# A change to a kernel

A Trainium2 kernel in raw Bass. Each change is traced through the code before it is run; then its result is given, and at the end why.

## The inputs

From the reference program:

~~~python
kernel_name = 'mk_decoder_preln_d1_seqx_r8_b1de40'
~~~

The reference program's inputs, by name, type and shape:

~~~text
x: float32 [4, 256, 256]
ctx_2048: float32 [4, 256, 256]
L0_attn_w_attn: float32 [256, 384]
L0_attn_w_proj: float32 [256, 256]
L0_attn_norm_w: float32 [256]
L0_xattn_q_w: float32 [256, 256]
L0_xattn_q_b: float32 [256]
L0_xattn_k_w: float32 [256, 256]
L0_xattn_k_b: float32 [256]
L0_xattn_v_w: float32 [256, 256]
L0_xattn_v_b: float32 [256]
L0_xattn_k_img_w: float32 [256, 256]
L0_xattn_k_img_b: float32 [256]
L0_xattn_v_img_w: float32 [256, 256]
L0_xattn_v_img_b: float32 [256]
L0_xattn_o_w: float32 [256, 256]
L0_xattn_o_b: float32 [256]
L0_xattn_norm_q_w: float32 [256]
L0_xattn_norm_k_w: float32 [256]
L0_xattn_norm_k_img_w: float32 [256]
L0_ffn_gate_weight: float32 [8, 256]
L0_ffn_gate_up_weights: float32 [8, 352, 256]
L0_ffn_down_weights: float32 [8, 256, 176]
L0_ffn_shared_gate_up: float32 [704, 256]
L0_ffn_shared_down: float32 [256, 352]
~~~

## The kernel

This version passes the check below. Parts that the changes do not touch are left out, as marked.

~~~python
from contextlib import ExitStack
import concourse.bass as bass
from concourse import mybir
ALU = mybir.AluOpType
ACT = mybir.ActivationFunctionType
AX = mybir.AxisListType
F32 = mybir.dt.float32
F32R = mybir.dt.float32r
BF16 = mybir.dt.bfloat16
U32 = mybir.dt.uint32
P = 128
B, S, D = 4, 256, 256
TT = S // P
KC = D // P
NH, HD, NKV = 16, 16, 4
GQ = NH // NKV
QKV = D + 2 * NKV * HD
E, F, FS = 8, 176, 352
FT = E * F + FS
NCH = -(-FT // P)
FLAST = FT - (NCH - 1) * P
NEC = E * F // P
# ... lines 23 to 27 left out
VW = 32
Q_BIAS, K_BIAS, V_BIAS, O_BIAS, Q_NORM, K_NORM, A_NORM = range(7)
class Signal:
    def __init__(self, sem, per):
        self.sem, self.per = sem, per
    def __call__(self, it, k):
        return self.sem, it * self.per + k
class Ring:
    def __init__(self, banks, ready, uses, wrap=True):
        self.banks, self.ready_sem, self.total = banks, ready, len(uses)
        self.place, last = {}, [None] * len(banks)
        for i, (key, reader) in enumerate(uses):
            b = i % len(banks)
            self.place[key] = [i, b, last[b]]
            last[b] = reader
        for key, reader in uses[:len(banks)]:
            if self.place[key][2] is None and wrap:
                self.place[key][2] = last[self.place[key][1]] + (-1,)
    def bank(self, key):
        return self.banks[self.place[key][1]]
    def ready(self, it, key):
        return self.ready_sem, it * self.total + self.place[key][0] + 1
    def wait_free(self, pe, it, key):
        if self.place[key][2] is None:
            return
        signal, k, *before = self.place[key][2]
        if before:
            if isinstance(it, int) and it == 0:
                return
            k -= signal.per
        pe.wait_ge(*signal(it, k))
# ... lines 59 to 78 stand in the diff
assert all(plan.count("F") == NCH + LAG for plan in PLAN.values()) and PLAN["vector"].count("r") == NR
HEAD = ["ln0s", "ln0n", "ctx", "ln0_T", "qkv", "self_split"]
ATTN = [st for st in PLAN["tensor"] if st[-1] not in "F+-"]
CHUNKS = [NCH - 1] + list(range(NEC, NCH - 1)) + list(range(NEC))
def build(nc, a):
# ... lines 84 to 87 left out
    with ExitStack() as ctx:
        def sb(name, shape, dt=F32):
            return ctx.enter_context(nc.sbuf_tensor(name, shape, dt))
        def sem(name):
            return ctx.enter_context(nc.semaphore(name))
# ... lines 93 to 95 left out
        wp = [sb("wp_" + s, [P, KC, D], F32R) for s in "hl"]
        wq = [sb("wq_" + s, [P, KC, D], F32R) for s in "hl"]
        wkv = [sb("wkv_" + s, [P, KC, 2 * D], F32R) for s in "hl"]
        wo = [sb("wo_" + s, [P, KC, D], F32R) for s in "hl"]
        wg = [sb("wg_" + s, [P, KC, GW], F32R) for s in "hl"]
        wu = [sb("wu_" + s, [P, KC, FT], F32R) for s in "hl"]
        wd = [sb("wd_" + s, [P, NCH, D], F32R) for s in "hl"]
        STAGE = 896
        stage = sb("stage", [P, 2, STAGE])
        rows = sb("rows", [P, 7, D])
        rope_c = sb("rope_c", [P, TT, HD])
        rope_s = sb("rope_s", [P, TT, HD])
        ident = sb("ident", [P, P])
# ... lines 109 to 116 left out
        x_in, x1, x2 = (sb(n, [P, TT, D]) for n in ("x_in", "x1", "x2"))
        xn = sb("xn", [P, TT, D])
        xT = [sb("xT_" + s, [P, KC, S], F32R) for s in "hl"]
        fT = [sb("fT_" + s, [P, KC, S], F32R) for s in "hl"]
        ctxT = sb("ctxT", [P, KC, S])
        cT = [sb("cT_" + s, [P, KC, S], F32R) for s in "hl"]
# ... lines 123 to 130 stand in the diff
        QT = sb("QT", [P, NH, S], BF16)
        KT_s = sb("KT_s", [P, NKV, S], BF16)
        KT_x = sb("KT_x", [P, NH, S], BF16)
        V_s = sb("V_s", [P, TT, NKV, VW])
        V_x = sb("V_x", [P, TT, NH, VW])
        mx = sb("mx", [P, NH, 3])
        nmx, nmr = sb("nmx", [P, TT, NH]), sb("nmr", [P, TT, NH])
# ... lines 138 to 144 stand in the diff
        cpT = stage[0:3 * E, 0, 2 * S:2 * S + P].bitcast(BF16)
        flat = stage[:].rearrange("p a n -> p (a n)")
        cb = flat[:, 3 * S:7 * S].rearrange("p (n s) -> p n s", n=2)
        act_p = [sb("act_" + s, [P, 2, S], F32R) for s in "hl"]
        gt = sb("gt", [P, 6, TT, E])
# ... lines 150 to 152 left out
        bank = [ctx.enter_context(nc.psum_tensor(f"bank{i}", [P, 512], F32)) for i in range(8)]
# ... lines 154 to 159 left out
        ln_stats, ln_mv, ln_ve, ln_rstd, xn_ready, xh_ready, xl_ready = (
            [sig(f"ln{k}_{n}", 1) for k in range(3)] for n in ("stats", "mv", "ve", "rstd", "xn_ready", "high_ready", "low_ready"))
        rope_parts, rot_ready, v_self, v_ctx = sig("rope_parts", TT), sig("rot_ready", TT), sig("v_self", TT), sig("v_ctx", TT)
        high_ready, rest_ready, middle_ready, low_ready = ({w: sig(f"{w}_{n}_ready", TT) for w in ("q", "k", "ck", "xq")}
                                                           for n in ("high", "rest", "middle", "low"))
        QT_ready, KTs_ready, KTx_ready = sig("QT_ready", 8), sig("KTs_ready", 1), sig("KTx_ready", 4)
        RMS = ["ctx_kv", "self_proj", "xq"]
# ... lines 167 to 169 left out
        exp_ready, oT_ready = sig("exp_ready", 2 * NH), sig("oT_ready", 8)
        rden_ready, y_ready, yh_ready, yl_ready = sig("rden_ready", 4), sig("y_ready", 4), sig("yh_ready", 2), sig("yl_ready", 2)
        res_ready, x1_ready, x2_ready = sig("res_ready", 2), sig("x1_ready", 1), sig("x2_ready", 1)
        tanh_ready, fa_ready, fb_ready = (sig(n, NCH) for n in ("tanh_ready", "fa_ready", "fb_ready"))
        fc_ready, cb_ready = sig("fc_ready", NEC), sig("cb_ready", (NEC + 1) // 2)
        ah_ready, al_ready, down_done = (sig(n, NCH) for n in ("ah_ready", "al_ready", "down_done"))
        lgT_ready, gate_step, gate_exp = sig("lgT_ready", 1), sig("gate_step", 14), sig("gate_exp", 1)
        cp_ready, cpT_ready, x3_ready, out_done = sig("cp_ready", 1), sig("cpT_ready", 1), sig("x3_ready", 1), sig("out_done", 16)
        g_readers = {"ln1_T": [(xl_ready[1], 1)], "ctx_kv": [(v_ctx, t + 1) for t in range(TT)],
# ... lines 179 to 186 stand in the diff
                for g in range(4):
                    g_readers[f"{name}{kind}{g}"] = [(signal, k * NH + 4 * g + j + 1) for j in range(4)]
        G = T = Ring(bank[0:4], sem("g_ready"), [((st, i), r) for st in ATTN for i, r in enumerate(g_readers.get(st, ()))])
        O = Ring([bank[4]], sem("pv_ready"),
# ... lines 191 to 197 stand in the diff
            if n == 1:
                f_uses.append((("router", 1), (gate_step, 2)))
            if n == 3:
                f_uses.append((("router", 2), (cpT_ready, 1)))
            if c < NEC and c % 2 == 0:
                f_uses.append((("cb", c // 2), (cb_ready, c // 2 + 1)))
        FR = Ring([bank[5], bank[6]], sem("f_ready"), f_uses, wrap=False)
        pieces = [(by_row_chunk("w_attn"), wqkv[0][:], wqkv[1][:]),
                  (by_row_chunk("k_img_w"), wkv[0][:, :, 0:D], wkv[1][:, :, 0:D]),
                  (by_row_chunk("v_img_w"), wkv[0][:, :, D:], wkv[1][:, :, D:]),
# ... lines 208 to 214 left out
                    pieces.append((a[name][c * P:(c + 1) * P, s0:s1].unsqueeze(1), w[0][:, c:c + 1, s0:s1], w[1][:, c:c + 1, s0:s1]))
        for c0 in range(0, NCH - 1, 3):
            c1 = min(c0 + 3, NCH - 1)
            pieces.append((a["wd"][c0 * P:c1 * P, :].rearrange("(c p) n -> p c n", p=P), wd[0][:, c0:c1], wd[1][:, c0:c1]))
# ... lines 219 to 225 stand in the diff
        def staged(n):
            rows_, c, w = pieces[n][1].shape
            assert c * w <= STAGE
            return stage[0:rows_, n % 2, 0:c * w].rearrange("p (c n) -> p c n", c=c)
# ... lines 230 to 232 left out
        CUT = {"q": (lambda t: heads(rot[:, t, 0:NH * HD]), stack, NH, QPOS),
               "k": (lambda t: heads(rot[:, t, NH * HD:]), stack_k, NKV, KPOS),
               "ck": (lambda t: heads(kn[:, t]), stack, NH, KPOS),
               "xq": (lambda t: heads(res[:, t]), stack, NH, QPOS)}
        def blocks(which, t):
            return CUT[which][1][:, t].rearrange("p h (r c) -> p h r c", c=HD)
        def cut_rest(e, engine, which, it):
            src, _, nh, (hpos, mpos, lpos) = CUT[which]
            for t in range(TT):
                e.wait_ge(*high_ready[which](it, t + 1))
                engine.tensor_tensor(src(t), src(t), blocks(which, t)[:, :, hpos][:, :, 0], ALU.subtract).then_inc(rest_ready[which].sem, 1)
            for t in range(TT):
                e.wait_ge(*middle_ready[which](it, t + 1))
                engine.tensor_tensor(blocks(which, t)[:, :, lpos], src(t), blocks(which, t)[:, :, mpos][:, :, 0], ALU.subtract)\
                    .then_inc(low_ready[which].sem, 1)
        def two(ap):
            return ap.rearrange("p (c n) -> p c n", c=2)
        def first(it):
            return isinstance(it, int) and it == 0
        def run(plan, it, steps, ffn_steps, attn=True, ffn=True, head=True, after=None):
            for i, st in enumerate(plan):
                name = st.rstrip("0123456789+-")
                if name == "F":
                    if ffn and ffn_steps:
                        ffn_steps(it - 1, plan[:i].count("F"))
# ... lines 258 to 273 left out
        def program(e, plan, steps, ffn_steps, after=None):
# ... lines 275 to 284 left out
        block = ctx.enter_context(nc.Block())
        @block.sync
        def _(sp):
# ... lines 288 to 293 left out
            for dst, name in ((ident, "ident"), (rope_c, "rope_c"), (rope_s, "rope_s"), (identb, "identb")):
# ... lines 295 to 310 left out
        def _(e):
            A = nc.scalar
            def weight(n):
                e.wait_ge(w_loaded[n % 2], 16 * (n // 2 + 1))
                A.copy(pieces[n][1], staged(n)).then_inc(wh_ready, 1)
            def context_high(it):
                e.wait_ge(*ctx_loaded(it, 16))
                A.copy(cT[0][:], ctxT[:]).then_inc(ch_ready.sem, 1)
            def x_load(it):
                e.wait_ge(*x1_ready(it - 1, 1))
                e.dma_start(x_in[:], x_v[it]).then_inc(x_loaded.sem, 16)
            def ctx_load(it):
# ... lines 323 to 325 left out
            def ln(k):
                ring = (H, G, R)[k]
                def step(it):
                    e.wait_ge(*ring.ready(it, (f"ln{k}_T", 0)))
                    dst = fT[0] if k == 2 else xT[0]
                    A.copy(dst[:], two(ring.bank((f"ln{k}_T", 0))[:])).then_inc(xh_ready[k].sem, 1)
                return step
            def cut(which, it, source_ready):
                src, _, nh, (hpos, mpos, _) = CUT[which]
                e.wait_ge(*source_ready)
                for t in range(TT):
                    A.copy(blocks(which, t)[:, :, hpos], src(t).unsqueeze(2).to_broadcast([P, nh, 3, HD])).then_inc(high_ready[which].sem, 1)
                for t in range(TT):
                    e.wait_ge(*rest_ready[which](it, t + 1))
# ... lines 340 to 350 stand in the diff
            def sumsq(st, src, ready):
                r = RMS.index(st)
                def step(it):
                    e.wait_ge(*ready(it))
                    for t in range(TT):
                        ins = A.activation(rot2[:, t, 0:D // 2].bitcast(BF16), src(t), ACT.Square, scale=D ** -0.5, accum_out=ssq[:, r, t:t + 1])
                    ins.then_inc(ssq_ready.sem, 1)
                return step
            def exps(kind, width):
                st = kind + "_attn"
                def step(it, g):
                    for j in range(4):
                        key = (f"{st}{g}", j)
                        n = 4 * g + j + (NH if kind == "x" else 0)
                        e.wait_ge(*T.ready(it, key))
                        groups = max((n - PSLOTS) // 4 + 1, 0)
                        e.wait_ge(O.ready_sem, it * O.total + groups)
                        A.activation(prob[:, n % PSLOTS, 0:width], T.bank(key)[:, 0:width], ACT.Exp, scale=HD ** -0.5)\
                            .then_inc(exp_ready.sem, 1)
                return step
            def place_maxima(k):
                def step(it):
                    e.wait_ge(*nmT_ready(it, k + 1))
                    for r in range(3):
# ... lines 375 to 384 stand in the diff
                     "ctx_split": ctx_split, "x_split": x_split,
                     "ctx_kv": sumsq("ctx_kv", lambda t: kn[:, t], lambda it: raw_ready(it, 1)),
                     "xq": sumsq("xq", lambda t: res[:, t], lambda it: raw_ready(it, 2)),
                     "self_proj": sumsq("self_proj", lambda t: G.bank(pb)[:, t * D:(t + 1) * D], lambda it: G.ready(it, pb)),
                     "self_nm": place_maxima(0), "x_nm": place_maxima(1), "self_attn": exps("self", S + P), "x_attn": exps("x", 2 * S), "self_y": y_high("self"), "x_y": y_high("x")}
            def ffn(it, n):
                if n < NCH:
                    r = P if CHUNKS[n] < NCH - 1 else FLAST
                    e.wait_ge(*FR.ready(it, ("gu", n)))
                    if n >= 2:
                        e.wait_ge(*al_ready(it, n - 1))
                    A.activation(act[0:r, n % 2], FR.bank(("gu", n))[0:r, 0:S], ACT.Tanh, scale=0.5).then_inc(tanh_ready.sem, 1)
                if n == 2:
                    e.wait_ge(*gate_step(it, 2))
                    A.activation(gt[:, 1], gt[:, 0], ACT.Exp).then_inc(gate_exp.sem, 1)
                if n < NCH and CHUNKS[n] < NEC and CHUNKS[n] % 2 == 0:
                    j = CHUNKS[n] // 2
                    e.wait_ge(*FR.ready(it, ("cb", j)))
                    if j >= 2:
                        e.wait_ge(*fc_ready(it, 2 * (j - 1)))
                    w = 2 * S if CHUNKS[n] + 1 < NEC else S
                    A.copy(cb[:, j % 2, 0:w], FR.bank(("cb", j))[:, 0:w]).then_inc(cb_ready.sem, 1)
                if 1 <= n <= NCH:
                    m = n - 1
                    c = CHUNKS[m]
                    r = P if c < NCH - 1 else FLAST
                    e.wait_ge(*(fc_ready(it, c + 1) if c < NEC else fb_ready(it, m + 1)))
                    if m >= 2:
                        e.wait_ge(*down_done(it, m - 1))
                    A.copy(act_p[0][0:r, m % 2], act[0:r, m % 2]).then_inc(ah_ready.sem, 1)
            weight(0)
            program(e, PLAN["scalar"], steps, ffn, lambda st: [weight(n) for n in W_AFTER.get(st, ())])
        @block.gpsimd
        def _(e):
            L = nc.gpsimd
            def weight(n):
                e.wait_ge(wh_ready, n + 1)
                L.tensor_tensor(pieces[n][2], staged(n), pieces[n][1], ALU.subtract).then_inc(wl_ready, 1)
            def context_low(it):
                e.wait_ge(*ch_ready(it, 1))
                L.tensor_tensor(cT[1][:], ctxT[:], cT[0][:], ALU.subtract).then_inc(cl_ready.sem, 1)
            def ln(k):
                def step(it):
                    e.wait_ge(*ln_mv[k](it, 1))
                    L.tensor_tensor(ve[:], mv[:, :, 1], eps[:, 0], ALU.add).then_inc(ln_ve[k].sem, 1)
                    e.wait_ge(*ln_ve[k](it, 1))
                    L.tensor_tensor(rstd[:], ve[:], neghalf[:], ALU.pow).then_inc(ln_rstd[k].sem, 1)
                return step
            def rms(st):
                r = RMS.index(st)
                def step(it):
                    e.wait_ge(*ssq_ready(it, r + 1))
                    L.tensor_tensor(ms[:, r], ssq[:, r], eps[:, 1], ALU.add).then_inc(ms_ready.sem, 1)
                    e.wait_ge(*ms_ready(it, r + 1))
# ... lines 439 to 445 stand in the diff
                    r = P if CHUNKS[m] < NCH - 1 else FLAST
                    e.wait_ge(*ah_ready(it, m + 1))
                    L.tensor_tensor(act_p[1][0:r, m % 2], act[0:r, m % 2], act_p[0][0:r, m % 2], ALU.subtract).then_inc(al_ready.sem, 1)
            L.memset(eps[:, 0], LN_EPS)
            L.memset(eps[:, 1], RMS_EPS)
            L.memset(neghalf[:], -0.5).then_inc(pool_const, 1)
# ... lines 452 to 455 left out
        def _(e):
# ... lines 457 to 475 left out
            def ln(k):
                src = (x_in, x1, x2)[k]
                def step(it):
                    e.wait_ge(*ln_rstd[k](it, 1))
                    for t in range(TT):
                        ins = V.tensor_scalar(xn[:, t], src[:, t], mv[:, t, 0:1], rstd[:, t:t + 1], ALU.subtract, ALU.mult)
                    ins.then_inc(xn_ready[k].sem, 1)
                return step
            def ln_low(k):
                ring = (H, G, R)[k]
                def step(it):
                    key = (f"ln{k}_T", 0)
                    e.wait_ge(*xh_ready[k](it, 1))
                    hl = fT if k == 2 else xT
                    V.tensor_tensor(hl[1][:], two(ring.bank(key)[:]), hl[0][:], ALU.subtract).then_inc(xl_ready[k].sem, 1)
                return step
            def qkv(it):
                pair = lambda ap, n: ap.rearrange("p (h c j) -> p h c j", c=HD // 2, j=2)
                n = NH + NKV
                for t in range(TT):
                    key = ("qkv", t)
                    e.wait_ge(*H.ready(it, key))
                    ps = H.bank(key)
                    qk = pair(ps[:, 0:n * HD], n)
                    cs = rope_c[:, t].rearrange("p (c j) -> p c j", j=2)
                    sn = rope_s[:, t].rearrange("p (c j) -> p c j", j=2)
                    V.tensor_tensor(heads(rot[:, t]), heads(ps[:, 0:n * HD]), rope_c[:, t].unsqueeze(1).to_broadcast([P, n, HD]), ALU.mult)
# ... lines 503 to 506 left out
                    V.tensor_copy(V_s[:, t, :, 0:HD], heads(ps[:, n * HD:QKV])).then_inc(v_self.sem, 1)
                    e.wait_ge(*rope_parts(it, t + 1))
                    V.tensor_tensor(rot[:, t], rot[:, t], rot2[:, t], ALU.add).then_inc(rot_ready.sem, 1)
            def ctx_kv(it):
                for t in range(TT):
                    key = ("ctx_kv", t)
                    e.wait_ge(*G.ready(it, key))
                    ps = G.bank(key)
                    ins = V.tensor_tensor(kn[:, t], ps[:, 0:D], rows[:, K_BIAS], ALU.add)
                    if t == TT - 1:
                        ins.then_inc(raw_ready.sem, 1)
                    V.tensor_tensor(V_x[:, t, :, 0:HD], heads(ps[:, D:]), heads(rows[:, V_BIAS]), ALU.add).then_inc(v_ctx.sem, 1)
            def norm(st, buf, row):
                r = RMS.index(st)
                def step(it):
                    e.wait_ge(*rms_ready(it, r + 1))
                    for t in range(TT):
                        ins = V.scalar_tensor_tensor(buf[:, t], buf[:, t], rrms[:, r, t:t + 1], rows[:, row], ALU.mult, ALU.mult)
                    ins.then_inc(normed.sem, 1)
                return step
            def evacuate(st, count, dst, ready):
                def step(it):
                    for i in range(count):
                        e.wait_ge(*G.ready(it, (st, i)))
                        out, signal = dst(i)
                        V.tensor_copy(out, G.bank((st, i))[0:SW, :].bitcast(BF16).rearrange("p (h s) -> p h s", s=S)).then_inc(signal.sem, 1)
                return step
            def row_max(kind):
                st = kind + "_max"
                def step(it, h):
                    key = (f"{st}{h // 4}", h % 4)
                    e.wait_ge(*T.ready(it, key))
                    ps = T.bank(key)
                    if kind == "self":
                        ins = V.tensor_reduce(mx[:, h], ps[:, 0:3 * P].rearrange("p (b k) -> p b k", k=P), AX.X, ALU.max)
                    else:
                        ins = V.tensor_reduce(mx[:, h, 0:TT], two(ps[:]), AX.X, ALU.max)
# ... lines 544 to 546 left out
                    k = 0 if kind == "self" else 1
                    e.wait_ge(*head_max(it, (k + 1) * NH))
                    if kind == "self":
# ... lines 550 to 556 left out
                    V.scalar_tensor_tensor(nmr[:], nmx[:], -1.0, nmp[:, :, 0], ALU.mult, ALU.subtract).then_inc(nm_step.sem, 1)
# ... lines 558 to 560 left out
                    V.tensor_tensor(nmp[:, :, 2], nmr[:], nmp[:, :, 1], ALU.subtract).then_inc(nmp_ready.sem, 1)
                return step
            def nm_out(kind):
                def step(it):
                    key = (kind + "_nm", 0)
                    e.wait_ge(*G.ready(it, key))
                    V.tensor_copy(nmT[:], G.bank(key)[0:3 * NH, 0:S]).then_inc(nmT_ready.sem, 1)
                return step
            def attn(kind):
                st = kind + "_attn"
                def step(it, after):
                    for g in ((), (0,), (1,), (2, 3))[after]:
                        e.wait_ge(*O.ready(it, (st, g)))
# ... lines 574 to 596 stand in the diff
                r = RMS.index("self_proj")
                e.wait_ge(*rms_ready(it, r + 1))
                for t in range(TT):
                    ins = V.scalar_tensor_tensor(res[:, t], G.bank(key)[:, t * D:(t + 1) * D], rrms[:, r, t:t + 1], rows[:, A_NORM],
                                                 ALU.mult, ALU.mult)
                ins.then_inc(res_ready.sem, 1)
                e.wait_ge(*res_ready(it, 1))
                V.tensor_tensor(x1[:], res[:], x_in[:], ALU.add).then_inc(x1_ready.sem, 1)
            def xq(it):
                key = ("xq", 0)
                e.wait_ge(*G.ready(it, key))
                V.tensor_tensor(res[:], two(G.bank(key)[:]), rows[:, Q_BIAS].unsqueeze(1).to_broadcast([P, TT, D]), ALU.add)\
                    .then_inc(raw_ready.sem, 1)
            def stored(it):
                carry(*out_done(it, 16))
            def x_proj(it):
                key = ("x_proj", 0)
                e.wait_ge(*R.ready(it, key))
                V.tensor_tensor(res[:], two(R.bank(key)[:]), rows[:, O_BIAS].unsqueeze(1).to_broadcast([P, TT, D]), ALU.add)\
                    .then_inc(res_ready.sem, 1)
                e.wait_ge(*res_ready(it, 2))
                V.tensor_tensor(x2[:], res[:], x1[:], ALU.add).then_inc(x2_ready.sem, 1)
# ... lines 619 to 625 stand in the diff
                     "x_T": evacuate("x_T", 4, lambda i: (QT[0:SW, 4 * i:4 * i + 4], QT_ready), None),
                     "self_max": row_max("self"), "x_max": row_max("x"), "self_attn": attn("self"), "x_attn": attn("x"),
                     "self_o": out_tokens("self"), "x_o": out_tokens("x"), "self_proj": self_proj, "xq": xq, "x_proj": x_proj, "stored": stored}
            def router(it, k):
                lg = FR.bank(("router", 1))[:, 0:TT * E].rearrange("p (t e) -> p t e", e=E)
                wide = lambda ap: ap.unsqueeze(2).to_broadcast([P, TT, E])
                if k == 0:
                    e.wait_ge(*FR.ready(it, ("router", 1)))
                elif k in (5, 6):
                    carry(*gate_step(it, k))
                else:
                    e.wait_ge(*gate_step(it, k))
                if k == 0:
                    ins = V.tensor_reduce(gm[:, 0], lg, AX.X, ALU.max)
                elif k == 1:
                    ins = V.tensor_tensor(gt[:, 0], lg, wide(gm[:, 0]), ALU.subtract)
                elif k == 2:
                    e.wait_ge(*gate_exp(it, 1))
                    ins = V.tensor_reduce(gm[:, 1], gt[:, 1], AX.X, ALU.add)
                elif k == 3:
                    ins = V.reciprocal(gm[:, 2], gm[:, 1])
                elif k == 4:
                    ins = V.tensor_tensor(gt[:, 2], gt[:, 1], wide(gm[:, 2]), ALU.mult)
                elif k == 5:
                    for t in range(TT):
                        ins = V.max(top[:, t], gt[:, 2, t])
                elif k == 6:
                    for t in range(TT):
                        ins = V.max_index(topi[:, t], top[:, t], gt[:, 2, t])
                elif k == 7:
                    ins = V.tensor_copy(topf[:], topi[:])
                elif k == 8:
                    for j in range(2):
                        ins = V.tensor_tensor(gt[:, 3 + j], iota_e[:].unsqueeze(1).to_broadcast([P, TT, E]),
                                              topf[:, :, j:j + 1].to_broadcast([P, TT, E]), ALU.is_equal)
                elif k == 9:
                    ins = V.tensor_tensor(gt[:, 3], gt[:, 3], gt[:, 4], ALU.add)
                elif k == 10:
                    ins = V.tensor_tensor(gt[:, 5], gt[:, 3], gt[:, 2], ALU.mult)
                elif k == 11:
                    ins = V.tensor_copy(cp[:, :, 0], gt[:, 5])
                elif k == 12:
                    ins = V.tensor_tensor(gt[:, 4], gt[:, 5], cp[:, :, 0], ALU.subtract)
                elif k == 13:
                    ins = V.tensor_copy(cp[:, :, 1], gt[:, 4])
                else:
                    ins = V.tensor_tensor(cp[:, :, 2], gt[:, 4], cp[:, :, 1], ALU.subtract)
                ins.then_inc(gate_step.sem if k < NR - 1 else cp_ready.sem, 1)
            steps["router"] = router
            def ffn(it, n):
                if n < NCH:
                    c = CHUNKS[n]
                    r = P if c < NCH - 1 else FLAST
                    ps = FR.bank(("gu", n))
                    slot = act[0:r, n % 2]
                    if n == 0:
                        e.wait_ge(*FR.ready(it, ("gu", 0)))
                        V.tensor_copy(lgT[FLAST:FLAST + E, :], ps[FLAST:FLAST + E, 0:S]).then_inc(lgT_ready.sem, 1)
                    e.wait_ge(*tanh_ready(it, n + 1))
                    V.scalar_tensor_tensor(slot, slot, 1.0, ps[0:r, 0:S], ALU.add, ALU.mult).then_inc(fa_ready.sem, 1)
                    e.wait_ge(*fa_ready(it, n + 1))
                    V.scalar_tensor_tensor(slot, slot, 0.5, ps[0:r, S:2 * S], ALU.mult, ALU.mult).then_inc(fb_ready.sem, 1)
                    if n == 3:
                        e.wait_ge(*FR.ready(it, ("router", 2)))
# ... lines 690 to 694 left out
                if n == NCH + LAG - 1:
                    e.wait_ge(*down_done(it, NCH))
                    V.tensor_tensor(x2[:], two(Y[:]), x2[:], ALU.add).then_inc(x3_ready.sem, 1)
# ... lines 698 to 708 left out
        def _(e):
# ... lines 710 to 715 left out
            def tile(t):
                return slice(t * P, (t + 1) * P)
# ... lines 718 to 720 left out
            def values_bank_free(it):
                if not first(it):
                    e.wait_ge(*oT_ready(it - 1, 4))
            def ln(k):
                ring = (H, G, R)[k]
                def step(it):
# ... lines 727 to 732 left out
                    ring.wait_free(e, it, key)
# ... lines 734 to 736 left out
                    ins.then_inc(ring.ready_sem, 1)
                return step
            def qkv(it):
                weights(it, 1)
                e.wait_ge(*xh_ready[0](it, 1))
                e.wait_ge(*xl_ready[0](it, 1))
                for t in range(TT):
                    key = ("qkv", t)
                    H.wait_free(e, it, key)
                    product(H.bank(key)[:, 0:QKV], xT, tile(t), wqkv, slice(0, QKV), range(KC)).then_inc(H.ready_sem, 1)
            def ctx_kv(it):
# ... lines 748 to 750 left out
                for t in range(TT):
                    key = ("ctx_kv", t)
                    G.wait_free(e, it, key)
                    product(G.bank(key)[:], cT, tile(t), wkv, slice(0, 2 * D), range(KC)).then_inc(G.ready_sem, 1)
            def unstack(st, cuts):
                def step(it):
                    i = 0
                    for which in cuts:
                        _, stk, nh, _ = CUT[which]
                        e.wait_ge(*low_ready[which](it, TT))
                        for h0 in range(0, nh, 4):
                            key = (st, i)
                            G.wait_free(e, it, key)
                            ps = G.bank(key)[0:SW, :].bitcast(BF16).rearrange("p (h s) -> p h s", s=S)
                            for h in range(4):
                                for t in range(TT):
                                    ins = e.transpose(ps[:, h, tile(t)], stk[:, t, h0 + h, :], identb[:])
                            ins.then_inc(G.ready_sem, 1)
                            i += 1
                return step
            def self_max(it, g):
# ... lines 772 to 774 left out
                for h in range(4 * g, 4 * g + 4):
                    key = (f"self_max{g}", h % 4)
                    ps = T.bank(key)
                    T.wait_free(e, it, key)
                    e.matmul(ps[:, 0:3 * P].rearrange("p (b k) -> p b k", k=P)[:, 0:3:2], identb[:], mask_q[:].unsqueeze(1).to_broadcast([P, 2, P]),
                             start=True, stop=False, skip_group_check=True)
                    e.matmul(ps[:, 0:P], QT[0:SW, h, 0:P], KT_s[0:SW, h // GQ, 0:P], start=False, stop=False, skip_group_check=True)
                    e.matmul(ps[:, P:3 * P], QT[0:SW, h, P:S], KT_s[0:SW, h // GQ, :], start=False, stop=True, skip_group_check=True)\
                        .then_inc(T.ready_sem, 1)
            def x_max(it, g):
                e.wait_ge(*QT_ready(it, 4 + g + 1))
                e.wait_ge(*KTx_ready(it, g + 1))
                for h in range(4 * g, 4 * g + 4):
# ... lines 788 to 792 left out
                    ins.then_inc(T.ready_sem, 1)
            def attn(kind):
                st = kind + "_attn"
                k = 0 if kind == "self" else 1
                def values(it, g):
                    if kind == "self" and g == 0 and not first(it):
                        e.wait_ge(*xl_ready[2](it - 1, 1))
                    if kind == "x" and g == 0 and not (isinstance(it, int) and it == B - 1):
# ... lines 801 to 803 left out
                    for kt in range(TT):
                        for j in range(4):
# ... lines 806 to 808 left out
                            v = V_s[:, kt, h // GQ, :] if kind == "self" else V_x[:, kt, h, :]
                            p = prob[:, (k * NH + h) % PSLOTS, :]
                            if kind == "self" and kt == 1:
                                o, p = out[VW * j:VW * (j + 1), P:S], p[:, S:S + P]
                            else:
                                o, p = out[VW * j:VW * (j + 1), 0:S], p[:, kt * S:(kt + 1) * S]
                            ins = e.matmul(o, v, p, start=kt == 0, stop=kt == TT - 1, skip_group_check=True, tile_position=(0, VW * j))
                    ins.then_inc(O.ready_sem, 1)
                def maxima(it):
                    key = (kind + "_nm", 0)
                    e.wait_ge(*nmp_ready(it, k + 1))
                    G.wait_free(e, it, key)
                    ps = G.bank(key)[0:3 * NH, 0:S]
                    for t in range(TT):
                        ins = e.matmul(ps[:, tile(t)], nmp[:, t].rearrange("p r h -> p (r h)"), identb[:], start=True, stop=True,
                                       skip_group_check=True)
                    ins.then_inc(G.ready_sem, 1)
                def step(it, group):
# ... lines 827 to 829 left out
                    for h in range(4 * group, 4 * group + 4):
                        key = (f"{st}{group}", h % 4)
                        ps = T.bank(key)
                        T.wait_free(e, it, key)
                        if kind == "self":
                            kT = KT_s[:, h // GQ]
                            e.matmul(ps[:, 0:3 * P].rearrange("p (b k) -> p b k", k=P)[:, 0:3:2], identb[:], mask_k[:].unsqueeze(1).to_broadcast([P, 2, P]),
                                     start=True, stop=False, skip_group_check=True)
                            e.matmul(ps[:, 0:S], kT[:, 0:P], QT[:, h, :], start=False, stop=False, skip_group_check=True)
                            ins = e.matmul(ps[:, S:S + P], kT[:, P:S], QT[:, h, P:S], start=False, stop=True, skip_group_check=True)
                        else:
                            kT = KT_x[:, h]
                            e.matmul(ps[:, 0:S], kT[:, 0:P], QT[:, h, :], start=True, stop=True, skip_group_check=True)
                            ins = e.matmul(ps[:, S:2 * S], kT[:, P:S], QT[:, h, :], start=True, stop=True, skip_group_check=True)
                        ins.then_inc(T.ready_sem, 1)
                        if h % 4 == 1 and h > 4:
                            values(it, h // 4 - 1)
                    if group == 3:
# ... lines 848 to 880 stand in the diff
                    ring.wait_free(e, it, (st, 0))
                    for t in range(TT):
                        ins = product(two(ring.bank((st, 0))[:])[:, t], lhs, tile(t), rhs, slice(0, D), range(KC))
                    ins.then_inc(ring.ready_sem, 1)
                return step
            (self_nm, self_attn), (x_nm, x_attn) = attn("self"), attn("x")
            steps = {"ln0_T": ln(0), "ln1_T": ln(1), "ln2_T": ln(2), "qkv": qkv, "ctx_kv": ctx_kv, "self_T": unstack("self_T", ("k", "q")), "ctx_T": unstack("ctx_T", ("ck",)), "x_T": unstack("x_T", ("xq",)),
                     "self_max": self_max, "x_max": x_max, "self_nm": self_nm, "x_nm": x_nm,
                     "self_attn": self_attn, "x_attn": x_attn, "self_o": to_tokens("self"), "x_o": to_tokens("x"),
                     "self_y": y_transposed("self"), "x_y": y_transposed("x"),
                     "self_proj": project("self_proj", xT, wp, 4, [(yh_ready, 1), (yl_ready, 1)]),
                     "xq": project("xq", xT, wq, 5, [(xh_ready[1], 1), (xl_ready[1], 1)]),
                     "x_proj": project("x_proj", xT, wo, 6, [(yh_ready, 2), (yl_ready, 2)])}
            def ffn(it, n):
                if n == 0:
                    e.wait_ge(wl_ready, NPIECE)
                    e.wait_ge(*xh_ready[2](it, 1))
                    e.wait_ge(*xl_ready[2](it, 1))
                if n < NCH:
# ... lines 900 to 904 left out
                    ps = FR.bank(key)
                    product(ps[0:FLAST + E if last else P, 0:S], wg, gc, fT, slice(0, S), range(KC))
                    product(ps[0:FLAST if last else P, S:2 * S], wu, uc, fT, slice(0, S), range(KC)).then_inc(FR.ready_sem, 1)
                if n == 1:
                    e.wait_ge(*lgT_ready(it, 1))
                    FR.wait_free(e, it, ("router", 1))
                    for t in range(TT):
                        ins = e.matmul(FR.bank(("router", 1))[:, t * E:(t + 1) * E], lgT[FLAST:FLAST + E, tile(t)],
                                       ident[FLAST:FLAST + E, FLAST:FLAST + E], start=True, stop=True, skip_group_check=True)
                    ins.then_inc(FR.ready_sem, 1)
                if n == 3:
# ... lines 916 to 919 left out
                    ins.then_inc(FR.ready_sem, 1)
                if n < NCH and CHUNKS[n] < NEC and CHUNKS[n] % 2 == 0:
# ... lines 922 to 927 left out
                    ins.then_inc(FR.ready_sem, 1)
                if n >= LAG:
# ... lines 930 to 934 left out
                    for t in range(TT):
                        for i, (ai, wi) in enumerate(((0, 0), (0, 1), (1, 0))):
                            ins = e.matmul(two(Y[:])[:, t], act_p[ai][0:r, m % 2, tile(t)], wd[wi][0:r, c, :],
# ... lines 938 to 941 left out
_OUT = ((B, S, D), "float32")
def _constants(np):
# ... lines 944 to 950 left out
    for e in range(E):
        sel_exp[:, e, e * F:(e + 1) * F] = 1.0
    return {"rope_c": by_tile(np.repeat(cos, 2, axis=1)), "rope_s": by_tile(np.stack([-sin, sin], axis=-1).reshape(S, HD)),
            "ident": np.eye(P, dtype=np.float32), "identb": np.eye(P, dtype=np.float32),
# ... lines 955 to 959 left out
def kernel(**inputs):
# ... lines 961 to 966 left out
    lay = {
# ... lines 968 to 971 left out
        "wg": _np.concatenate([gu[:, :F].reshape(E * F, D), sgu[:FS], g["L0_ffn_gate_weight"]]).T,
        "wu": _np.concatenate([gu[:, F:].reshape(E * F, D), sgu[FS:]]).T,
        "wd": _np.concatenate([g["L0_ffn_down_weights"].transpose(0, 2, 1).reshape(E * F, D), g["L0_ffn_shared_down"].T]),
        "rows": _np.stack([g["L0_xattn_" + n] for n in ("q_b", "k_img_b", "v_img_b", "o_b", "norm_q_w", "norm_k_img_w")]
# ... lines 976 to 979 left out
    for name, v in lay.items():
        v = _np.array(v, dtype=_ml_dtypes.bfloat16) if name in _BF16 else _np.ascontiguousarray(v)
        arrays["in_" + name] = v
        aps[name] = nc.dram_tensor("in_" + name, v.shape, mybir.dt.from_np(v.dtype), kind="ExternalInput").ap()
# ... lines 984 to 987 left out
~~~

## The check

Each version is built for the chip and then run in the instruction-level simulator with its race detector on. The run must end, and the outputs must be finite and agree with the reference within bounds. A version can fail by a data race, a semaphore race, a deadlock, NaN or inf, wrong values, a read of memory that it has not written, or a refusal by the build. The simulator fills memory that was never written with NaN and refuses most reads of bytes that still belong to an earlier tile.

## Change 1, to the kernel above

~~~diff
--- before.py
+++ after.py
@@ -59,20 +59,20 @@
 LAG = 2
 PLAN = {
     "tensor": """
-        self_T x_proj- self_max0 ln2_T- self_max1 F self_max2 F self_max3 F self_nm ctx_kv
-        self_attn0 self_attn1 self_attn2 self_attn3 F self_o F self_y self_proj F F ln1_T ctx_T xq F ln0_T+ F x_T
-        x_max0 qkv+ x_max1 F x_max2 x_max3 F x_nm F F x_attn0 x_attn1 F x_attn2 F x_attn3 F x_o x_y""",
+        self_T x_o- ctx_kv self_max0 x_y- self_max1 x_proj- self_max2 self_max3 ln2_T- self_nm F ctx_T F
+        self_attn0 self_attn1 self_attn2 self_attn3 self_o F self_y F self_proj F F ln1_T F xq F ln0_T+ F x_T
+        x_max0 qkv+ x_max1 F x_max2 F x_max3 F x_nm F F x_attn0 x_attn1 F x_attn2 F x_attn3""",
     "vector": """
-        self_T x_proj- ln2s- self_max0 self_max1 ln2n- self_max2 self_max3 ln2_T- self_max4 self_max5 self_max6 self_max7
-        F self_max8 self_max9 self_max10 self_max11 F self_max12 self_max13 self_max14 self_max15 r self_nm F r ctx_kv
-        r r self_attn0 r r r self_attn1 r r r self_attn2 r r r r r self_attn3 F self_o F self_y ctx_split self_proj
-        ln1s F F ln1n ln1_T ctx_T ln0s+ xq F ln0n+ x_split ln0_T+ F x_T
-        x_max0 x_max1 x_max2 x_max3 qkv+ x_max4 x_max5 x_max6 x_max7 F x_max8 x_max9 x_max10 x_max11
-        x_max12 x_max13 x_max14 x_max15 F x_nm F F x_attn0 x_attn1 F x_attn2 F x_attn3 F x_o self_split+ x_y stored-""",
+        self_T x_o- ctx_kv self_max0 self_max1 self_max2 self_max3 ctx_split x_y- self_max4 self_max5 self_max6 self_max7
+        x_proj- ln2s- self_max8 self_max9 self_max10 self_max11 self_max12 ln2n- self_max13 self_max14 self_max15 ln2_T-
+        self_nm F ctx_T F r r r r self_attn0 r r r self_attn1 r r r self_attn2 r r r r r self_attn3 self_o F self_y F
+        self_proj ln1s F ln1n F ln1_T ln0s+ F xq F ln0n+ x_split ln0_T+ F x_T
+        x_max0 x_max1 x_max2 x_max3 qkv+ x_max4 x_max5 x_max6 x_max7 F x_max8 x_max9 x_max10 x_max11 F
+        x_max12 x_max13 x_max14 x_max15 F x_nm F F x_attn0 x_attn1 F x_attn2 F x_attn3 stored-""",
     "scalar": """
-        ctx_load+ ln2s- ln2_T- F F self_nm F ctx_kv ctx+ self_attn0 self_attn1 self_attn2 self_attn3 F self_y F self_proj
-        ln1s F ctx_split F ln1_T x_load+ ln0s+ xq F x_split ln0_T+ F F F x_nm F F x_attn0 x_attn1 F x_attn2 F x_attn3 F
-        self_split+ x_y"""}
+        ctx_load+ ctx_kv x_y- ctx_split ln2s- ln2_T- self_nm F F ctx+ self_attn0 self_attn1 self_attn2 self_attn3
+        F self_y F self_proj ln1s F F ln1_T x_load+ ln0s+ F xq F x_split ln0_T+ F self_split+ F F F x_nm F F
+        x_attn0 x_attn1 F x_attn2 F x_attn3"""}
 PLAN = {engine: plan.split() for engine, plan in PLAN.items()}
 PLAN["gpsimd"] = PLAN["scalar"]
 NR = 15
@@ -123,8 +123,8 @@
         bn, mv = sb("bn", [P, TT, 6]), sb("mv", [P, TT, 2])
         ve, rstd = sb("ve", [P, TT]), sb("rstd", [P, TT])
         rot, rot2 = (sb(n, [P, TT, (NH + NKV) * HD]) for n in ("rot", "rot2"))
-        res = sb("res", [P, TT, D])
-        kn = sb("kn", [P, TT, D])
+        kn_res = sb("kn_res", [P, 2 * TT, D])
+        kn, res, oT = kn_res[:, 0:TT], kn_res[:, TT:], kn_res[:].rearrange("p a n -> p (a n)").rearrange("p (g s) -> p g s", g=4)
         ssq, ms, rrms = sb("ssq", [P, 3, TT]), sb("ms", [P, 3, TT]), sb("rrms", [P, 3, TT])
         stack = sb("stack", [P, TT, NH, SW], BF16)
         stack_k = sb("stack_k", [P, TT, NKV, SW], BF16)
@@ -138,7 +138,6 @@
         nmp = sb("nmp", [P, TT, 3, NH], BF16)
         nmT = sb("nmT", [3 * NH, S], BF16)
         prob = sb("prob", [P, PSLOTS, 2 * S])
-        oT = stack[:].rearrange("p t h c -> p (t h c)")[:, 0:8 * S].bitcast(F32).rearrange("p (g s) -> p g s", g=4)
         rden = sb("rden", [P, TT, NH])
         act = stage[:, 0, 0:2 * S].rearrange("p (n s) -> p n s", n=2)
         lgT = stage[:, 0, 2 * S:3 * S]
@@ -179,8 +178,7 @@
                      "self_T": [(KTs_ready, 1)] + [(QT_ready, i + 1) for i in range(4)],
                      "ctx_T": [(KTx_ready, i + 1) for i in range(4)], "x_T": [(QT_ready, i + 5) for i in range(4)],
                      "self_nm": [(nmT_ready, 1)], "x_nm": [(nmT_ready, 2)],
-                     "self_o": [(y_ready, 1), (y_ready, 2)], "x_o": [(y_ready, 3), (y_ready, 4)],
-                     "self_y": [(yl_ready, 1)], "x_y": [(yl_ready, 2)],
+                     "self_o": [(y_ready, 1), (y_ready, 2)], "self_y": [(yl_ready, 1)],
                      "self_proj": [(res_ready, 1)], "xq": [(raw_ready, 2)]}
         for kind, signal in (("_max", head_max), ("_attn", exp_ready)):
             for k, name in enumerate(("self", "x")):
@@ -191,7 +189,7 @@
                  [((st, g), (oT_ready, 4 * k + g + 1)) for k, st in enumerate(("self_attn", "x_attn")) for g in range(4)])
         H = Ring([bank[4]], sem("head_ready"), [(("ln0_T", 0), (xl_ready[0], 1)), (("qkv", 0), (v_self, 1)), (("qkv", 1), (v_self, 2))],
                  wrap=False)
-        R = Ring([bank[4]], sem("tail_ready"), [(("x_proj", 0), (res_ready, 2)), (("ln2_T", 0), (xl_ready[2], 1))], wrap=False)
+        R = Ring([bank[4]], sem("tail_ready"), [(("x_o", 0), (y_ready, 3)), (("x_o", 1), (y_ready, 4)), (("x_y", 0), (yl_ready, 2)), (("x_proj", 0), (res_ready, 2)), (("ln2_T", 0), (xl_ready[2], 1))], wrap=False)
         f_uses = []
         for n, c in enumerate(CHUNKS):
             f_uses.append((("gu", n), (fb_ready, n + 1)))
@@ -219,7 +217,7 @@
         pieces.append((a["wd"][(NCH - 1) * P:FT, :].unsqueeze(1), wd[0][0:FLAST, NCH - 1:NCH], wd[1][0:FLAST, NCH - 1:NCH]))
         NPIECE = len(pieces)
         W_AFTER = {"ln0_T": range(1, 3), "self_split": range(3, NSMALL)}
-        late = ["ctx_kv", "self_attn3", "self_y", "self_proj", "ctx_split", "x_split", "x_nm", "x_attn3", "x_y"]
+        late = ["ctx_split", "self_nm", "self_attn3", "self_y", "self_proj", "ln1_T", "x_split", "x_nm", "x_attn3"]
         per = -(-(NPIECE - NSMALL) // len(late))
         for i, st in enumerate(late):
             W_AFTER[st] = range(min(NSMALL + i * per, NPIECE), min(NSMALL + (i + 1) * per, NPIECE))
@@ -340,11 +338,11 @@
                     A.copy(blocks(which, t)[:, :, mpos], src(t).unsqueeze(2).to_broadcast([P, nh, 2, HD])).then_inc(middle_ready[which].sem, 1)
             def self_split(it):
                 if not first(it):
-                    e.wait_ge(*G.ready(it - 1, ("x_o", 1)))
+                    e.wait_ge(*G.ready(it - 1, ("x_T", 3)))
                 cut("q", it, rot_ready(it, TT))
                 cut("k", it, rot_ready(it, TT))
             def ctx_split(it):
-                e.wait_ge(*G.ready(it, ("self_o", 1)))
+                e.wait_ge(*G.ready(it, ("self_T", 4)))
                 cut("ck", it, normed(it, 1))
             def x_split(it):
                 cut("xq", it, normed(it, 2))
@@ -375,10 +373,11 @@
                         e.dma_start(QT[SW + r:SW + r + 1], nmT[r * NH:(r + 1) * NH]).then_inc(nm_placed.sem, 16)
                 return step
             def y_high(kind):
+                ring = R if kind == "x" else G
                 def step(it):
                     key = (kind + "_y", 0)
-                    e.wait_ge(*G.ready(it, key))
-                    A.copy(xT[0][:], two(G.bank(key)[:])).then_inc(yh_ready.sem, 1)
+                    e.wait_ge(*ring.ready(it, key))
+                    A.copy(xT[0][:], two(ring.bank(key)[:])).then_inc(yh_ready.sem, 1)
                 return step
             pb = ("self_proj", 0)
             steps = {"x_load": x_load, "ctx_load": ctx_load, "ctx": context_high, "ln0_T": ln(0), "ln1_T": ln(1), "ln2_T": ln(2), "self_split": self_split,
@@ -439,7 +438,7 @@
                     L.tensor_tensor(rrms[:, r], ms[:, r], neghalf[:], ALU.pow).then_inc(rms_ready.sem, 1)
                 return step
             steps = {"ctx": context_low, "ln0s": ln(0), "ln1s": ln(1), "ln2s": ln(2),
-                     "self_split": lambda it: cut_rest(e, L, "k", it), "ctx_split": lambda it: cut_rest(e, L, "ck", it), "ctx_kv": rms("ctx_kv"), "self_proj": rms("self_proj"), "xq": rms("xq")}
+                     "self_split": lambda it: (cut_rest(e, L, "q", it), cut_rest(e, L, "k", it)), "ctx_split": lambda it: cut_rest(e, L, "ck", it), "ctx_kv": rms("ctx_kv"), "self_proj": rms("self_proj"), "xq": rms("xq")}
             def ffn(it, n):
                 if 1 <= n <= NCH:
                     m = n - 1
@@ -574,23 +573,25 @@
                         V.tensor_copy(oT[:, g], O.bank((st, g))[:, 0:S]).then_inc(oT_ready.sem, 1)
                 return step
             def out_tokens(kind):
+                ring = R if kind == "x" else G
                 k = 0 if kind == "self" else 1
                 def step(it):
                     for t in range(TT):
                         key = (kind + "_o", t)
-                        e.wait_ge(*G.ready(it, key))
-                        ps = G.bank(key)[:].rearrange("p (h c) -> p h c", c=VW)
+                        e.wait_ge(*ring.ready(it, key))
+                        ps = ring.bank(key)[:].rearrange("p (h c) -> p h c", c=VW)
                         V.reciprocal(rden[:, t], ps[:, :, HD]).then_inc(rden_ready.sem, 1)
                         e.wait_ge(*rden_ready(it, k * TT + t + 1))
                         V.tensor_tensor(heads(xn[:, t]), ps[:, :, 0:HD], rden[:, t].unsqueeze(2).to_broadcast([P, NH, HD]), ALU.mult)\
                             .then_inc(y_ready.sem, 1)
                 return step
             def y_low(kind):
+                ring = R if kind == "x" else G
                 k = 0 if kind == "self" else 1
                 def step(it):
                     key = (kind + "_y", 0)
                     e.wait_ge(*yh_ready(it, k + 1))
-                    V.tensor_tensor(xT[1][:], two(G.bank(key)[:]), xT[0][:], ALU.subtract).then_inc(yl_ready.sem, 1)
+                    V.tensor_tensor(xT[1][:], two(ring.bank(key)[:]), xT[0][:], ALU.subtract).then_inc(yl_ready.sem, 1)
                 return step
             def self_proj(it):
                 key = ("self_proj", 0)
@@ -619,7 +620,7 @@
             steps = {"ln0s": ln_stats_of(0), "ln1s": ln_stats_of(1), "ln2s": ln_stats_of(2), "ln0n": ln(0), "ln1n": ln(1), "ln2n": ln(2),
                      "ln0_T": ln_low(0), "ln1_T": ln_low(1), "ln2_T": ln_low(2),
                      "self_nm": nm_out("self"), "x_nm": nm_out("x"), "self_y": y_low("self"), "x_y": y_low("x"),
-                     "qkv": qkv, "ctx_kv": ctx_kv, "ctx_split": norm("ctx_kv", kn, K_NORM), "self_split": lambda it: cut_rest(e, V, "q", it),
+                     "qkv": qkv, "ctx_kv": ctx_kv, "ctx_split": norm("ctx_kv", kn, K_NORM),
                      "x_split": lambda it: (norm("xq", res, Q_NORM)(it), cut_rest(e, V, "xq", it)),
                      "self_T": evacuate("self_T", 5, lambda i: (QT[0:SW, 4 * i - 4:4 * i], QT_ready) if i else (KT_s[0:SW], KTs_ready), None),
                      "ctx_T": evacuate("ctx_T", 4, lambda i: (KT_x[0:SW, 4 * i:4 * i + 4], KTx_ready), None),
@@ -848,33 +849,34 @@
                         values(it, 3)
                 return maxima, step
             def to_tokens(kind):
+                ring = R if kind == "x" else G
                 k = 0 if kind == "self" else 1
                 def step(it):
                     e.wait_ge(*oT_ready(it, 4 * (k + 1)))
                     for t in range(TT):
                         key = (kind + "_o", t)
-                        G.wait_free(e, it, key)
+                        ring.wait_free(e, it, key)
                         for g in range(4):
-                            ins = e.transpose(G.bank(key)[:, g * P:(g + 1) * P], oT[:, g, tile(t)], ident[:])
-                        ins.then_inc(G.ready_sem, 1)
+                            ins = e.transpose(ring.bank(key)[:, g * P:(g + 1) * P], oT[:, g, tile(t)], ident[:])
+                        ins.then_inc(ring.ready_sem, 1)
                 return step
             def y_transposed(kind):
+                ring = R if kind == "x" else G
                 k = 0 if kind == "self" else 1
                 def step(it):
                     key = (kind + "_y", 0)
-                    G.wait_free(e, it, key)
+                    ring.wait_free(e, it, key)
                     e.wait_ge(*y_ready(it, (k + 1) * TT))
                     for c in range(KC):
                         for t in range(TT):
-                            ins = e.transpose(two(G.bank(key)[:])[:, c, tile(t)], xn[:, t, c * P:(c + 1) * P], ident[:])
-                    ins.then_inc(G.ready_sem, 1)
+                            ins = e.transpose(two(ring.bank(key)[:])[:, c, tile(t)], xn[:, t, c * P:(c + 1) * P], ident[:])
+                    ins.then_inc(ring.ready_sem, 1)
                 return step
             def project(st, lhs, rhs, n, waits):
                 ring = R if st == "x_proj" else G
                 def step(it):
                     if st == "x_proj":
                         e.wait_ge(wl_ready, n)
-                        e.wait_ge(*oT_ready(it, 8))
                     weights(it, n)
                     for w, k in waits:
                         e.wait_ge(*w(it, k))
~~~

### Trace

1. Hunks in order.
 - PLAN: `x_o` and `x_y` become tail steps of the previous item. `ctx_kv` and `ctx_split` move early, `self_split+` moves before F9, and the `F` and `r` marks move.
 - Buffers: `kn`, `res` and `oT` become views of one `kn_res` [P,4,256]. The `oT` view of `stack` goes.
 - Rings: `x_o` and `x_y` leave G (banks 0-3) for R (bank 4).
 - `late`: a new list of places for weight pieces.
 - Scalar: the splits wait on `("x_T", 3)` and `("self_T", 4)`. `y_high` picks its ring.
 - GpSimd takes the q rest/low cuts from Vector.
 - Vector: `out_tokens` and `y_low` pick their ring. Vector's `self_split` goes.
 - Tensor: `to_tokens` and `y_transposed` pick their ring. `x_proj` loses its `oT_ready` 8 wait.

2. Counts. FT = 1408+352 = 1760, so NCH = 14, NEC = 11 and F needs 14+2 = 16.
 - Tensor: F0 and F1 lie before `self_attn0`, F2 after `self_o`, F3 after `self_y`, F4-F8 up to `x_T`, F9-F11 among `x_max`, F12-F13 after `x_nm`, F14 and F15. That is 16.
 - Vector is 16 by the same places, scalar 16.
 - `r`: 4+3+3+5 = 15 = NR. The assertion holds.

3. Shapes. `kn_res` is 2*2*256 = 1024 fp32 per partition, or 4096 bytes. The view `(g s)` with g=4 gives s=256. `kn` is g 0-1 and `res` is g 2-3. The two former tensors held the same 4096 bytes together, so space does not grow.

4. Does a self `oT` copy destroy `kn` too early? The first copy is in Vector `self_attn1`. Vector passed `ctx_T` before it, which waits for `G.ready` of the transposes. Tensor's `unstack` waited `low_ready["ck"]` at TT, and each low cut waits its middle cut. The scalar and GpSimd reads of `kn` are therefore complete. Closed by `e.wait_ge(*low_ready[which](it, TT))`.

5. Do `ctx_kv` and `x_proj-` overwrite the previous item's x `oT`? Vector runs `x_o-` first, waiting `ring.ready` for t=0 and t=1, which Tensor increments on its last transposes of `oT`. Only then does Vector write `kn`, and `res` later. For the x copies, `res` is last read by the xq cuts: Vector's own low cuts wait for scalar's middle ones, and before its copies Vector passes `x_T`, which waits for `G.ready` of transposes that Tensor issued behind `low_ready["xq"]` at TT. Both directions are ordered.

6. `stack` writers in turn: q cut, ck cut, xq cut, next q cut. The ck cut waits `("self_T", 4)`, the last q transpose group. The xq cut waits `normed` 2, which Vector gives after evacuating `ctx_T`. The next q cut waits `("x_T", 3)`. GpSimd's new order q then k matches scalar's `cut("q")`, `cut("k")`, so those handshakes finish.

7. Bank 4: the first R use is `("x_o", 0)` with wrap=False, so `wait_free` returns at once. It is preceded by `e.wait_ge(*oT_ready(it, 4 * (k + 1)))`, 8 for x, so Vector has read every value bank use; its H reads came earlier on Vector. The removed `x_proj` wait is covered by this earlier wait on Tensor. The later R uses chain through y_ready 3, 4, yl_ready 2, res_ready 2.

8. Does `self_split+` before scalar F9 block itself? It waits `rot_ready` from Vector `qkv+`. Vector reaches that after F8, `x_T` and `x_max0` to `x_max3`. Scalar has issued F8, and none of those Vector steps needs scalar's F9. Tensor likewise has `qkv+` before F9. No cycle here.

9. Router placement. The call `ffn_steps(it - 1, plan[:i].count("F"))` makes the third F of a plan n=2. Vector's steps after F1 are `r r r r self_attn0`, so routers 0, 1, 2 and 3 come before any self attention copy. Router 0 needs `("router", 1)`, which Tensor produces at n=1: met. Router 1 raises gate_step to 2. Router 2 executes `e.wait_ge(*gate_exp(it, 1))`. Who raises gate_exp? Only scalar's `if n == 2:` block, `A.activation(gt[:, 1], gt[:, 0], ACT.Exp).then_inc(gate_exp.sem, 1)`. The diff leaves that block alone.

10. Where is scalar n=2 now? The new scalar plan reads `self_nm F F ctx+ self_attn0 self_attn1 self_attn2 self_attn3 F`: F2 follows all self attention. In the old plan it was `F F self_nm F` ahead of `self_attn0`, and Vector had its third F before the third `r`. So the relation to Vector has changed.

11. Can scalar reach F2 while Vector stands at router 2? Inside `ffn(it, 2)`, scalar first executes `e.wait_ge(*FR.ready(it, ("gu", 2)))`. Tensor makes that product at its third F, after `self_o`. `to_tokens("self")` waits `oT_ready(it, 4)`. The only increments of oT_ready are in Vector's `self_attn1` to `self_attn3`, all behind router 2. The cycle is:
 - Vector router 2 waits for scalar n=2 (gate_exp).
 - Scalar n=2 waits for Tensor `("gu", 2)`.
 - Tensor F2 stands behind `self_o`, which waits for oT_ready 4.
 - oT_ready is at most the earlier items' count until Vector leaves router 2.

12. Could an earlier item's counts satisfy any wait? `Signal.__call__` adds it*per. For the first FFN item (it-1 = 0), gate_exp needs 1 from 0. oT_ready for current item 1 needs 8+4 = 12 and stands at 8. Nothing fills either. For item 0 the FFN is absent (`it - 1` has no item), so the stop comes in the second pass. Lines 258 to 273, which dispatch `r`, are left out, but the plan position of `r` before `self_attn0` is printed.

13. Remaining places, briefly. `late` puts pieces only at steps present in the scalar plan. `y_high("x")` and `y_low("x")` write `xT` after Tensor's `x_y` transposes, which Tensor issues after `qkv+`; matmuls complete in program order per the Trainium skill's TensorE page, so `qkv` has read `xT`. No race shows.

14. Weighing. The buffer and ring moves are each ordered by a printed wait. The plan cycle of step 11 is independent of timing and is met on every schedule in the second pass. Forecast: the engines stop waiting on each other, with Vector at gate_exp, scalar at f_ready and Tensor at oT_ready.

Verdict before the run: it deadlocks (chance of passing: 3 in 100).

### Result

The version deadlocked.

~~~text
DeadlockException: Deadlock detected!
simulate(): machine quiescent with 7 timeline(s) still parked — deadlock:
  Core 0: ACT waits for PE, PE waits for DVE, DVE waits for ACT.
  The program has branches, so an instruction said to be still to come may never run.
  Core 0: ACT is stuck at I-464 (RegisterAlu, just before kernel.py:366): g_ready (Sem189) is 125 and must be >= 126. PE I-3466 (Matmult, kernel.py:768) adds 1 on each pass of its loop, and PE is stuck in that loop at I-3840; 173 more instructions would add to it.
  Core 0: PE is stuck at I-3840 (EventSemaphore, just before kernel.py:816): oT_ready (Sem166) is 8 and must be >= 9. DVE I-1987 (TensorCopy, kernel.py:573) would add 1, but comes 13 instructions after I-1965, where DVE is stuck; 15 more instructions would add to it.
  Core 0: DVE is stuck at I-1965 (TensorReduce, kernel.py:645): gate_exp (Sem184) is 0 and must be >= 1. ACT I-502 (Activation, kernel.py:398) would add 1, but comes 21 instructions after I-464, where ACT is stuck; 2 more instructions would add to it.
  Core 0: PL is stuck at I-1312 (TensorTensor, kernel.py:447): ah_ready (Sem179) is 1 and must be >= 2. ACT I-399 (TensorCopy, kernel.py:413) adds 1 on each pass of its loop, and ACT is stuck in that loop at I-464; 41 more instructions would add to it.
  Core 0: SP is stuck at I-5851 (FusedRegOps, just before kernel.py:303): x3_ready (Sem187) is 0 and must be >= 1. DVE I-2343 (TensorTensor, kernel.py:698) would add 1, but comes 199 instructions after I-1965, where DVE is stuck; 2 more instructions would add to it.
~~~

## Trying a fix

Step 11 found this cycle of engines, though not all of its waits. DVE waits for `gate_exp` 0 >= 1; ACT stops earlier, at `g_ready` 125 >= 126 in `exps`; PE stops before `self_o`, at `oT_ready` 8 >= 9. The moved third scalar `F` caused it. Exp needs only `gate_step` 2, so scalar's second `F` can issue it.

~~~diff
--- before.py
+++ after.py
@@ -394,5 +394,5 @@
                         e.wait_ge(*al_ready(it, n - 1))
                     A.activation(act[0:r, n % 2], FR.bank(("gu", n))[0:r, 0:S], ACT.Tanh, scale=0.5).then_inc(tanh_ready.sem, 1)
-                if n == 2:
+                if n == 1:
                     e.wait_ge(*gate_step(it, 2))
                     A.activation(gt[:, 1], gt[:, 0], ACT.Exp).then_inc(gate_exp.sem, 1)
~~~

Scalar signals `tanh_ready` 2 before its new wait, Vector then leaves F1, and Tensor's F1 feeds routers 0 and 1. None of these needs scalar attention, so `gate_exp` arrives before router 2. It still rises once per item, and no buffer grows. The remaining risk is a fault later in the second pass, which this stop hid. The printed waits after F2 show no further cycle, but some lines are left out. Chance of passing: 86 in 100.

The patched version passed the check.

The pass confirms that Vector gets past router 2 and that no later fault stops the build or the simulated run; the patched version was not run on a chip. It cures the fault and keeps every line of the change. It adds one order: scalar's first `act_p[0]` copy, `ctx+` and the self exponentials now stand behind routers 0 and 1. The sentence that the moved third scalar `F` caused the stop is incomplete, since the change also moved Tensor's third `F` behind `self_o`. Moving scalar's `F` back alone would leave scalar waiting for `("gu", 2)`, which Tensor makes only after `self_o`.

## Why change 1 failed

The rule is that an increment which a wait needs must not stand, in its own engine's order, behind work that needs the waiter to go on. It comes from the code's semaphore waits. A chip would hang too, since the Trainium skill's page on debugging hangs names unsatisfiable waits as a cause. The old plans put the third F of scalar and of Tensor ahead of `self_attn0`, which protected the same lines.

Tensor issues `values(it, g)` inside the score loop: group 0 after head 5, group 1 after head 9. The printed O ring has one bank, so group 1 must wait for Vector's copy of group 0, and head 10's scores never come. G has 87 uses per item, 28 of them before self attention, and 87+28+10 is where its count stops.

The trace in hindsight. Steps 9 and 10 decided it, and they hold: router 2 before the self copies, the only gate_exp increment behind scalar's self attention.

Step 11 names a real blocked chain, but not the one met first. It asks about scalar inside `ffn(it, 2)`, a place that scalar never reached in that pass. Tensor stopped inside self attention, at the value bank wait, before the wait for 12 in `self_o` that step 12 counts. Its sentence on the only increments of `oT_ready` is too wide, because the `x_attn` copies raise it too. They come later on Vector, so the chain is unchanged.

Step 14 is false in "scalar at f_ready": scalar was at g_ready.

The second pass and the standing 8 of step 12 are confirmed, and its left-out dispatch lines did not matter. The pass of the patched version supports the closings of steps 4 to 8 in the simulator.

To carry over. When a change moves steps in per-engine plans, take each semaphore that a moved step waits on or raises, and find the increments that each wait needs and their places in the producers' plans. Then follow every wait inside the steps between, ring waits included, since one of them can close the cycle before the step suspected.
